# A change to a kernel

A Trainium2 kernel in raw Bass. Each change is traced through the code before it is run; then its result is given, and at the end why.

## The inputs

From the reference program:

~~~python
kernel_name = 'mk_seq_preln_d1_jaxref_r2_fc97ed'
_drawn_inputs = setup_inputs
def setup_inputs(seed: int=0):
    np.random.seed(seed)
    _w = jnp.asarray
    def _L0_attn_setup():
        import jax, jax.numpy as jnp
        import numpy as np
        EPS = 1e-08
        def unit_projection(x):
            f = jnp.fft.fft(x)
            f = f / (jnp.abs(f) + EPS)
            return jnp.fft.ifft(f).real
        def bind(a, b):
            return jnp.fft.ifft(jnp.fft.fft(a) * jnp.fft.fft(b)).real
        def unbind(s, a):
            return jnp.fft.ifft(jnp.fft.fft(s) * jnp.conj(jnp.fft.fft(a))).real
        key = jax.random.key(seed)
        B, S, D = (4, 2048, 512)
        ks = jax.random.split(key, 7)
        scale = 1.0 / np.sqrt(D)
        x = jax.random.normal(ks[0], (B, S, D), dtype=jnp.float32)
        Wq = jax.random.uniform(ks[1], (D, D), jnp.float32, -scale, scale)
        bq = jax.random.uniform(ks[2], (D,), jnp.float32, -scale, scale)
        Wk = jax.random.uniform(ks[3], (D, D), jnp.float32, -scale, scale)
        bk = jax.random.uniform(ks[4], (D,), jnp.float32, -scale, scale)
        Wv = jax.random.uniform(ks[5], (D, D), jnp.float32, -scale, scale)
        bv = jax.random.uniform(ks[6], (D,), jnp.float32, -scale, scale)
        return {'x': x, 'Wq': Wq, 'bq': bq, 'Wk': Wk, 'bk': bk, 'Wv': Wv, 'bv': bv}
    _L0_attn_in = _L0_attn_setup()
    def _L0_ffn_setup():
        import jax, jax.numpy as jnp
        import numpy as np
        DIM = 512
        DEPTH = 7
        PAR = 8
        N_NODES = 2 ** (DEPTH + 1) - 1
        WIDTH = PAR * N_NODES
        key = jax.random.key(seed)
        k1, k2, k3, k4 = jax.random.split(key, 4)
        init_k = float(np.sqrt(1.0 / DIM))
        init_k2 = float(np.sqrt(1.0 / ((DEPTH + 1) * PAR)))
        oldx = jax.random.normal(k1, (4, 1024, DIM), dtype=jnp.float32)
        W_in = jax.random.uniform(k2, (WIDTH, DIM), jnp.float32, -init_k, init_k)
        b_in = jax.random.uniform(k3, (WIDTH,), jnp.float32, -init_k, init_k)
        W_out = jax.random.uniform(k4, (DIM, WIDTH), jnp.float32, -init_k2, init_k2)
        return {'oldx': oldx, 'W_in': W_in, 'b_in': b_in, 'W_out': W_out}
    _L0_ffn_in = _L0_ffn_setup()
    _d = {'L0_attn_x': _L0_attn_in['x'], 'L0_attn_Wq': _L0_attn_in['Wq'], 'L0_attn_bq': _L0_attn_in['bq'], 'L0_attn_Wk': _L0_attn_in['Wk'], 'L0_attn_bk': _L0_attn_in['bk'], 'L0_attn_Wv': _L0_attn_in['Wv'], 'L0_attn_bv': _L0_attn_in['bv'], 'L0_ffn_W_in': _L0_ffn_in['W_in'], 'L0_ffn_b_in': _L0_ffn_in['b_in'], 'L0_ffn_W_out': _L0_ffn_in['W_out']}
    _x0 = _d['L0_attn_x']
    _d['L0_attn_x'] = jax.random.normal(jax.random.fold_in(jax.random.key(seed), 1), (2, 4096, 512), dtype=_x0.dtype)
    del _x0
    return _d
def setup_inputs(seed=0):
    import zlib
    import numpy as np
    out = dict(_drawn_inputs(seed))
    spreads = {}
    factors = {'L0_ffn_b_in': 5.354}
    for name, (base, spread) in spreads.items():
        noise = np.random.default_rng([zlib.crc32(name.encode()), seed]).standard_normal(out[name].shape)
        drawn = base * np.exp(spread * noise) if base else spread * noise
        out[name] = jnp.asarray(drawn.astype(out[name].dtype))
    for name, factor in factors.items():
        out[name] = (out[name] * factor).astype(out[name].dtype)
    return out
~~~

## The kernel

This version passes the check below. Parts that the changes do not touch are left out, as marked.

~~~python
from contextlib import ExitStack
import concourse.bass as bass
from concourse import mybir
P = 128
D = 512
KT = D // P
SEQ = 4096
TOK = 8192
T = 256
J = T // P
NB = TOK // T
SEQ_BLOCKS = SEQ // T
TREES = 8
NODES = 255
INNER = 127
GATHERED = (0, 1, 2)
LEAVES = len(GATHERED)
ROUNDS = ((0, 1, 2),)
ROUND_OF = {g: rnd for rnd, part in enumerate(ROUNDS) for g in part}
COLUMN = {}
for _t in range(TREES):
    for _c in range(1 if _t in GATHERED else 2):
        COLUMN[_t, _c] = len(COLUMN)
DENSE = len(COLUMN)
WIDTH = DENSE * P
ROW, ROW_BIAS, ROW_OUT = 1028, 512, 516
HB = D // 2
QI = D // 4 - 1
INSIDE = [*range(1, QI + 1, 2), *range(2, QI + 1, 2)]
ODDS = (QI + 1) // 2
MIRRORED = ([m for m in INSIDE] + [HB - m for m in INSIDE] + [D - m for m in INSIDE] + [HB + m for m in INSIDE]
            + [0, D // 4, HB, 3 * D // 4])
HALVES = ([D // 4, *range(1, QI + 1)], [0, *(HB - m for m in range(1, QI + 1))],
          [3 * D // 4, *(D - m for m in range(1, QI + 1))], [HB, *(HB + m for m in range(1, QI + 1))])
FOLD_ROWS = [e for part in HALVES for e in part]
EVEN_COLS = HB + 1
COS_EVEN, COS_ODD = slice(0, QI + 2), slice(QI + 2, 2 * QI + 3)
SIN_ODD, SIN_EVEN = slice(2 * QI + 3, 3 * QI + 4), slice(3 * QI + 4, D)
ALU = mybir.AluOpType
ACT = mybir.ActivationFunctionType
F32 = mybir.dt.float32
F16 = mybir.dt.float16
BF16 = mybir.dt.bfloat16
U32 = mybir.dt.uint32
I32 = mybir.dt.int32
AX_X = mybir.AxisListType.X
RMAX = bass.bass_isa.ReduceOp.max
X_SCALE = 2.0 ** 11
LN_EPS = 1e-5
UNIT_EPS = 1e-8
ROOT_DOWN = 2.0 ** -28
ONE_EXP = 1 << 23
LEAST_EXP = 89
TOP = 14
A_DOWN = 2.0 ** -10
OFF_PATH = 2.0 ** 71
HELD = 4
TABLE_SCALE = 2.0 ** 14
IDFT_SCALE = 2.0 / D / TABLE_SCALE
K, V, Q, G_IN, G_OUT = range(5)
GROUPS = 5
PIECES = 4
FOLD_RING = 5
WARM = 30
ARENA = 26392
def build(nc, x, wk, wv, wq, b_kvq, w_in_t, b_in_t, w_out_t, dft, eye, table_hi, table_lo, running_d,
          path_d, flags, keep_d, leaf_rows, leaf_ids, out):
    with ExitStack() as ctx:
        def sb(name, shape, dt=F32):
            return ctx.enter_context(nc.sbuf_tensor(name, shape, dt))
        def sem(name):
            return ctx.enter_context(nc.semaphore(name))
        wf_hi = sb("wf_hi", [P, 3, KT, D], F16)
        wf_lo = sb("wf_lo", [P, 3, KT, D], F16)
        win_mem = sb("win_mem", [P, KT * WIDTH])
        wout_mem = sb("wout_mem", [P, DENSE * D])
        half = KT * WIDTH // 2
        win_hi = win_mem[:, 0:half].bitcast(F16).rearrange("p (k w) -> p k w", k=KT)
        win_lo = win_mem[:, half:].bitcast(F16).rearrange("p (k w) -> p k w", k=KT)
        wout_hi = wout_mem[:, 0:half].bitcast(F16).rearrange("p (m d) -> p m d", d=D)
        wout_lo = wout_mem[:, half:].bitcast(F16).rearrange("p (m d) -> p m d", d=D)
        tab_hi = sb("tab_hi", [P, D], F16)
        tab_lo = sb("tab_lo", [P, D], F16)
        running = sb("running", [P, 2 * P + 3])
        upper, full, row_of = running[:, 0:P], running[:, P:2 * P], running[0:96, 2 * P:2 * P + 3]
        path = sb("path", [P, 2 * P], F16)
        flag = sb("flag", [P, 2])
        keep = sb("keep", [P, NB + 1])
        bias_f = sb("bias_f", [P, KT, 3])
        bias_im0 = sb("bias_im0", [P, 3])
        bias_in = sb("bias_in", [P, 2, TREES])
        thr = sb("thr", [P, TREES])
        eps_s = sb("eps_s", [P, 3])
        eps_sp = sb("eps_sp", [P, J, 3])
        ln_eps = sb("ln_eps", [P, 1])
        root_warm = sb("root_warm", [P, 1])
        s_logit = sb("s_logit", [P, 1])
        s_act = sb("s_act", [P, 1])
        s_out = sb("s_out", [P, 1])
        off = sb("off", [P, 1])
        off_inv = sb("off_inv", [P, 1])
        one = sb("one", [P, 1])
        leaf_id = sb("leaf_id", [P, LEAVES], F16)
        on_leaf = sb("on_leaf", [P, LEAVES, T], F16)
        leaf_row = sb("leaf_row", [P, LEAVES, J], U32)
        leaf_dot = sb("leaf_dot", [P, LEAVES, J])
        leaf_act = sb("leaf_act", [P, LEAVES, J])
        mx = sb("mx", [P, GROUPS, 16])
        top = sb("top", [1, GROUPS])
        mxp = sb("mxp", [P, GROUPS])
        mxa = sb("mxa", [P, GROUPS])
        sc = sb("sc", [P, GROUPS])
        inv = sb("inv", [P, GROUPS])
        arena = sb("arena", [P, ARENA])
        spot = [0]
        def take(words):
            spot[0] += words
            return arena[:, spot[0] - words:spot[0]]
        raw = take(3 * 4 * T).rearrange("p (x c t) -> p x c t", x=3, c=4)
        sq = take(4 * T).rearrange("p (c t) -> p c t", c=4)
        mag = take(3 * 2 * T).rearrange("p (x c t) -> p x c t", x=3, c=2)
        prod = take(8 * T).rearrange("p (m c t) -> p m c t", m=4, c=2)
        cum = take(4 * T).rearrange("p (c t) -> p c t", c=4)
        z_hi = take(2 * T).bitcast(F16).rearrange("p (c t) -> p c t", c=4)
        z_lo = take(2 * T).bitcast(F16).rearrange("p (c t) -> p c t", c=4)
        x1 = take(J * D).rearrange("p (j d) -> p j d", j=J)
        kept = take(J * D).rearrange("p (j d) -> p j d", j=J)
        abs_s = arena[:, spot[0] - 2 * J * D:spot[0]]
        xa = take(J * D).rearrange("p (j d) -> p j d", j=J)
        xr = take(J * D).rearrange("p (j d) -> p j d", j=J)
        xn1 = take(J * D).rearrange("p (j d) -> p j d", j=J)
        xt = take(4 * T).bitcast(F16).rearrange("p (j h k t) -> p j h k t", j=J, h=2, k=KT)
        ffn_spot = spot[0]
        a_hi = take(DENSE * T // 2).bitcast(F16).rearrange("p (m t) -> p m t", m=DENSE)
        a_lo = take(DENSE * T // 2).bitcast(F16).rearrange("p (m t) -> p m t", m=DENSE)
        fetched = take(LEAVES * J * ROW).rearrange("p (g j w) -> p g j w", g=LEAVES, j=J)
        x2t = take(4 * T).bitcast(F16).rearrange("p (j h k t) -> p j h k t", j=J, h=2, k=KT)
        y = fetched[:, LEAVES - 1, :, 0:D]
        xn_pair = sb("xn_pair", [P, J, 2, D], F16)
        odd = sb("odd", [P, J, 2 * QI + 2])
        fold = sb("fold", [P, 4 * QI])
        dec = sb("dec", [P, HELD, T], BF16)
        sp_raw = sb("sp_raw", [96, T])
        sp_den = sb("sp_den", [P, J, 3])
        sp_hat = sb("sp_hat", [P, J, 3])
        sp_kv = sb("sp_kv", [P, 2 * J + 1])
        sp_z = sb("sp_z", [P, J])
        sp_carry = sb("sp_carry", [P, 1])
        carry = sb("carry", [P, 4])
        nb1 = sb("nb1", [P, J])
        st1 = sb("st1", [P, J, 6])
        mv1 = sb("mv1", [P, J, 2])
        rs1 = sb("rs1", [P, J])
        st2 = sb("st2", [P, J, 6])
        mv2 = sb("mv2", [P, J, 2])
        rs2 = sb("rs2", [P, J])
        ffn_mem = arena[:, ffn_spot:ffn_spot + DENSE * D]
        wout_s = ffn_mem
        wnat_s = win_mem[:, 0:6144].rearrange("p (x k d) -> p x k d", x=3, k=KT)
        late = ffn_spot + DENSE * D
        dft_s = arena[:, late:late + 1024].rearrange("p (k f) -> p k f", k=2)
        ident = arena[:, late + 1024:late + 1024 + P]
        ones = arena[:, late + 1024 + P:late + 1024 + 2 * P]
        win_s = wout_mem[:, :]
        w_even = arena[:, 0:3072].rearrange("p (x k d) -> p x k d", x=3, k=2)
        w_odd = arena[:, 3072:6144].rearrange("p (x k d) -> p x k d", x=3, k=2)
        b_nat = sb("b_nat", [P, KT, 3])
        b_pair = sb("b_pair", [P, 2, 2, 3])
        fb_s = sb("fb_s", [P, KT, 3])
        bank_p = [ctx.enter_context(nc.psum_tensor(f"bank_p{n}", [P, D], F32)) for n in range(2)]
        bank_l = [ctx.enter_context(nc.psum_tensor(f"bank_l{n}", [P, D], F32)) for n in range(4)]
        bank_i = [ctx.enter_context(nc.psum_tensor(f"bank_i{n}", [P, D], F32)) for n in range(J)]
        xn2 = [bank_i[j][:, :] for j in range(J)]
        total = [bank_l[2 + j][:, :] for j in range(J)]
        sp_rows = bank_p[1][:, 0:3 * J].rearrange("p (j q) -> p j q", q=3)
        sp_sums = bank_p[1][:, 8:8 + J + 1]
        sp_size = bank_p[1][:, 16:16 + 3 * J].rearrange("p (j q) -> p j q", q=3)
        fold_bank = [*bank_l[0:3], *bank_i]
        const_in = sem("const_in")
        dft_in = sem("dft_in")
        proj_in = [sem(f"proj_in{q}") for q in range(3)]
        win_in = sem("win_in")
        flag_in = sem("flag_in")
        wout_in = sem("wout_in")
        cleared = sem("cleared")
        b_pair_ready = sem("b_pair_ready")
        even_ready = sem("even_ready")
        odd_rows_ready = [sem(f"odd_rows_ready{q}") for q in range(3)]
        fold_full = sem("fold_full")
        biases_scaled = sem("biases_scaled")
        ffn_consts_done = sem("ffn_consts_done")
        fb_full = sem("fb_full")
        fb_copied = sem("fb_copied")
        rows_summed = sem("rows_summed")
        bias_peaks_ready = sem("bias_peaks_ready")
        bias_peak_ready = sem("bias_peak_ready")
        peak_ready = sem("peak_ready")
        bound_full = sem("bound_full")
        grp_all = sem("grp_all")
        grp_step = sem("grp_step")
        scaled = sem("scaled")
        consts_done = sem("consts_done")
        wf_hi_done = sem("wf_hi_done")
        wf_lo_done = sem("wf_lo_done")
        win_hi_done = sem("win_hi_done")
        win_lo_done = sem("win_lo_done")
        wout_hi_done = sem("wout_hi_done")
        wout_lo_done = sem("wout_lo_done")
        x_loaded = sem("x_loaded")
        xr_ready = sem("xr_ready")
# ... lines 211 to 281 left out
        def steps(eng, first, step, last=None):
            first()
            step(0, True, True)
            with eng.Fori(1, NB - 2) as i:
                step(i, True, True)
            step(NB - 2, True, False)
            step(NB - 1, False, False)
            if last is not None:
                last()
        def chunks(flat):
            w = flat.shape[1] // PIECES
            return [flat[:, c * w:(c + 1) * w] for c in range(PIECES)]
        N_CONST = 6
# ... lines 295 to 298 left out
            def transpose(j, dst, done):
                sp.dma_start_transpose(out=dst[:, j].rearrange("p h k t -> p (h k) t"),
                                       in_=xn_pair[:, j].rearrange("p h d -> p (h d)")).then_inc(done, 16)
# ... lines 302 to 335 left out
            def held(value):
                return value if isinstance(value, int) else sp.snap(sp.to_reg(value))
# ... lines 338 to 373 left out
        def _(pe):
# ... lines 375 to 408 left out
            def peaks_in_row(g):
                pe.wait_ge(peak_ready, 2 * (g - G_IN) + 1)
                pe.matmul(bank_l[3][0:1, 0:P], mxp[:, g:g + 1], ident[:, :], start=True, stop=True).then_inc(bound_full, 1)
            def peak_to_all(g):
                pe.wait_ge(peak_ready, 2 * (g - G_IN) + 2)
                pe.matmul(bank_l[3][:, 0:1], ones[0:1, :], top[0:1, g:g + 1], start=True, stop=True).then_inc(bound_full, 1)
# ... lines 415 to 420 left out
            def project(n, q):
                for part, emptied in enumerate((raw_re, raw_im)):
# ... lines 423 to 439 left out
                    last.then_inc(proj_full, 1)
            def logits(i, t, c):
                if c == 0 and t == 0:
                    pe.wait_ge(x2t_ready, 16 * J * (i + 1))
                    if isinstance(i, int) and i == 0:
                        pe.wait_ge(win_hi_done, PIECES)
                        pe.wait_ge(win_lo_done, PIECES)
                        pe.wait_ge(grp_all, GROUPS)
                if c == 0 and t >= 4:
                    pe.wait_ge(a_lo_ready, TREES * i + t - 3)
                elif c == 0 and (not isinstance(i, int) or i):
                    if t < J:
                        pe.wait_ge(y_ready, J * (i - 1) + t + 1)
                    else:
                        pe.wait_ge(leaf_added, LEAVES * i)
                w = COLUMN[t, c] * P
                for k in range(KT):
                    for m, (a, b) in enumerate(((win_hi, 0), (win_hi, 1), (win_lo, 0))):
                        mm = pe.matmul(bank_l[t % 4][:, c * T:(c + 1) * T], a[:, k, w:w + P], x2t[:, :, b, k, :],
                                       start=(c == 0 and k == 0 and m == 0),
                                       stop=((t, c + 1) not in COLUMN and k == KT - 1 and m == 2))
                if (t, c + 1) not in COLUMN:
                    mm.then_inc(logit_full, 1)
            def counts(i, t):
                pe.wait_ge(dec_ready, TREES * i + t + 1)
                for c in range(2):
                    mm = pe.matmul(bank_l[t % 4][:, c * T:(c + 1) * T], path[:, c * P:(c + 1) * P],
                                   dec[:, t % HELD, :], start=False, stop=(c == 1), skip_group_check=True)
                mm.then_inc(count_full, 1)
            def nyquist_rows(n):
                pe.wait_ge(raw_im, 3 * n + 3)
                for j in range(J):
                    mm = pe.matmul(sp_rows[:, j, :], sp_raw[:, j * P:(j + 1) * P], row_of, start=True, stop=True)
                mm.then_inc(sp_rows_full, 1)
            def nyquist_sums(n):
                pe.wait_ge(sp_kv_ready, n + 1)
                pe.matmul(sp_sums[:, 0:3], upper, sp_kv[:, 0:3], start=True, stop=False)
                pe.matmul(sp_sums[:, 0:3], full, sp_kv[:, 2:5], start=False, stop=True).then_inc(sp_sums_full, 1)
            def leaf_rows_of(i, rnd):
                if rnd:
                    pe.wait_ge(leaf_row_ready, len(ROUNDS) * i + rnd)
                for g in ROUNDS[rnd]:
                    pe.wait_ge(leaf_ready, LEAVES * i + g + 1)
                    for j in range(J):
                        mm = pe.matmul(bank_p[0][:, J * g + j:J * g + j + 1], on_leaf[:, g, j * P:(j + 1) * P],
                                       leaf_id[:, g:g + 1], start=True, stop=True)
                mm.then_inc(leaf_row_full, 1)
# ... lines 487 to 501 left out
                                           start=(m == 0 and a is a_hi and w is wout_hi),
                                           stop=(m == DENSE - 1 and a is a_lo))
                if trees[-1] == TREES - 1:
                    mm.then_inc(out_full, 1)
            def transform_back(i):
                n = i + 1
                pe.wait_ge(z_hi_ready, 2 * n + 2)
                pe.wait_ge(z_lo_ready, 2 * n + 2)
                pe.wait_ge(leaf_row_ready, len(ROUNDS) * (i + 1))
                pe.wait_ge(sp_carry_ready, n + 1)
                pe.wait_ge(x2t_ready, 16 * J * (i + 1))
                pe.wait_ge(xn2_kept, J * (i + 1))
                for j in range(J):
                    inverse_transform(j)
            def inverse_transform(j):
                tok = slice(j * P, (j + 1) * P)
                for c, cols in ((0, COS_EVEN), (1, COS_ODD), (2, SIN_EVEN), (3, SIN_ODD)):
                    pairs = [(z_hi[:, c, tok], tab_hi[:, cols]), (z_hi[:, c, tok], tab_lo[:, cols]),
                             (z_lo[:, c, tok], tab_hi[:, cols])]
                    last = products(bank_i[j][:, cols], pairs, None)
                last.then_inc(idft_full, 1)
            def warm_up():
                for _ in range(WARM):
                    pe.matmul(bank_l[3][:, 0:P], ones[:, :], ones[:, :], start=True, stop=True)
            def first():
                pe.wait_ge(cleared, 1)
                warm_up()
                pe.wait_ge(dft_in, 16 * 2)
                fold_tile(K, 0)
                bound_of(K)
                fold_tile(K, 1)
                fold_tile(K, 2)
                bound_of(V)
                bias_fold()
                fold_tile(K, 3)
                for m in range(KT):
                    fold_tile(V, m)
                bound_of(Q)
                pe.wait_ge(xt_ready, 16 * J)
                project(0, K)
                fold_tile(Q, 0)
                fold_tile(Q, 1)
                project(0, V)
                fold_tile(Q, 2)
                fold_tile(Q, 3)
                project(0, Q)
                pe.wait_ge(const_in, 16 * N_CONST)
                nyquist_rows(0)
                pe.wait_ge(win_in, 16 * 3)
                peaks_in_row(G_IN)
                peak_to_all(G_IN)
                nyquist_sums(0)
                pe.wait_ge(z_hi_ready, 2)
                pe.wait_ge(z_lo_ready, 2)
                pe.wait_ge(sp_carry_ready, 1)
                for j in range(J):
                    inverse_transform(j)
            def step(i, attn, nxt):
                n = i + 1
                if attn:
                    project(n, K)
                    project(n, V)
                if isinstance(i, int) and i == 0:
                    peaks_in_row(G_OUT)
                    peak_to_all(G_OUT)
                if attn:
                    project(n, Q)
                logits(i, 0, 0)
                logits(i, 1, 0)
                counts(i, 0)
                if attn:
                    nyquist_rows(n)
                logits(i, 2, 0)
                logits(i, 3, 0)
                counts(i, 1)
                counts(i, 2)
                logits(i, 3, 1)
                logits(i, 4, 0)
                leaf_rows_of(i, 0)
                counts(i, 3)
                logits(i, 4, 1)
                logits(i, 5, 0)
                counts(i, 4)
                logits(i, 5, 1)
                logits(i, 6, 0)
                logits(i, 6, 1)
                logits(i, 7, 0)
                logits(i, 7, 1)
                counts(i, 5)
                counts(i, 6)
                if attn:
                    nyquist_sums(n)
                down(i, 0, range(TREES))
                down(i, 1, range(0, 6))
                if attn:
                    transform_back(i)
                down(i, 1, range(6, TREES))
            steps(pe, first, step)
        @block.scalar
        def _(act):
            def std(n, mv, rs, have, done):
                act.wait_ge(have, J * (n + 1))
                act.activation(rs[:, :], mv[:, :, 1], ACT.Sqrt, bias=ln_eps[:, 0:1],
                               scale=X_SCALE ** -2).then_inc(done, 1)
            def shifted(n):
                act.wait_ge(ln1_shift, n - 1)
                act.wait_ge(xn1_lo_ready, J * n)
                for j in range(J):
                    act.activation(xn1[:, j, :], xa[:, j, :], ACT.Identity, bias=nb1[:, j:j + 1],
                                   scale=rs1[:, j:j + 1]).then_inc(ln1_done, 1)
            def nyquist_size(n):
                act.wait_ge(sp_rows_full, n + 1)
                act.activation(sp_size, sp_rows, ACT.Abs).then_inc(sp_abs_ready, 1)
            def z_high(n):
                act.wait_ge(z_sum, n + 1)
                act.activation(z_hi[:, 0:2, :], prod[:, 0], ACT.Copy).then_inc(z_hi_ready, 1)
                act.activation(z_hi[:, 2:4, :], prod[:, 2], ACT.Copy).then_inc(z_hi_ready, 1)
            def high(n, xn, normalised, done):
                for j in range(J):
                    act.wait_ge(normalised, J * n + j + 1)
                    act.activation(xn_pair[:, j, 0, :], xn[:, j, :], ACT.Copy).then_inc(done, 1)
            def high2(n, j):
                act.wait_ge(ln2_done, J * n + j + 1)
                act.activation(xn_pair[:, j, 0, :], xn2[j], ACT.Copy).then_inc(xn2_hi_ready, 1)
            def keep_row(n, j):
                if not isinstance(n, int) or n:
                    act.wait_ge(leaf_dot_ready, LEAVES * n)
                act.wait_ge(xn2_lo_ready, J * n + j + 1)
                act.activation(kept[:, j, :], xn2[j], ACT.Copy).then_inc(xn2_kept, 1)
            def begin_total(i, j):
                act.wait_ge(a_lo_ready, TREES * i + 7 + j)
                act.activation(total[j], x1[:, j, :], ACT.Copy).then_inc(total_begun, 1)
            def odd_copy(n, j):
                if not isinstance(n, int) or n:
                    act.wait_ge(x1_unfolded, J * (n - 1) + j + 1)
                act.wait_ge(idft_full, J * n + j + 1)
                act.activation(odd[:, j, :], bank_i[j][:, COS_ODD.start:SIN_ODD.stop],
                               ACT.Copy).then_inc(odd_ready, 1)
            def evac_re(n, q):
                act.wait_ge(proj_full, 6 * n + 2 * q + 1)
                for c in range(2):
                    ins = act.activation(raw[:, q, c, :], bank_p[0][:, c * T:(c + 1) * T], ACT.Identity,
                                         bias=bias_f[:, c, q:q + 1])
                ins.then_inc(raw_re, 1)
            def evac_im(n, q):
                act.wait_ge(proj_full, 6 * n + 2 * q + 2)
                if q == 0 and (not isinstance(n, int) or n):
                    act.wait_ge(sp_rows_full, n)
                act.activation(sp_raw[32 * q:32 * q + 1, :], bank_p[1][0:1, 0:T], ACT.Identity,
                               bias=bias_f[0:1, 2, q:q + 1])
# ... lines 652 to 661 left out
            def root(n, q):
                act.wait_ge(ss_ready, 3 * n + q + 1)
                act.activation(mag[:, q], mag[:, q], ACT.Sqrt).then_inc(root_ready, 1)
            def leaf(i, g):
                act.wait_ge(count_full, TREES * i + GATHERED[g] + 1)
                if not isinstance(i, int) or i:
                    act.wait_ge(leaf_row_full, len(ROUNDS) * i)
                act.activation(on_leaf[:, g, :], bank_l[GATHERED[g] % 4][:, T:2 * T], ACT.Relu, bias=one[:, 0:1],
                               scale=off_inv[:, 0:1]).then_inc(leaf_ready, 1)
            def leaf_row_copy(i, rnd):
                act.wait_ge(leaf_row_full, len(ROUNDS) * i + rnd + 1)
                if not isinstance(i, int) or i:
                    for g in ROUNDS[rnd]:
                        act.wait_ge(leaf_fetched[g], 16 * J * i)
                g, n = ROUNDS[rnd][0], len(ROUNDS[rnd])
                act.activation(leaf_row[:, g:g + n, :].rearrange("p g j -> p (g j)"),
                               bank_p[0][:, J * g:J * (g + n)], ACT.Copy).then_inc(leaf_row_ready, 1)
            def leaf_silu(i, g):
                act.wait_ge(leaf_dot_ready, LEAVES * i + g + 1)
                if not isinstance(i, int) or i:
                    act.wait_ge(leaf_added, LEAVES * (i - 1) + g + 1)
                for j in range(J):
                    ins = act.activation(leaf_act[:, g, j:j + 1], leaf_dot[:, g, j:j + 1], ACT.Silu,
                                         bias=fetched[:, g, j, ROW_BIAS:ROW_BIAS + 1], scale=1.0 / X_SCALE)
                ins.then_inc(leaf_act_ready, 1)
            def silu(i, t):
                act.wait_ge(count_full, TREES * i + t + 1)
                for c in [c for c in range(2) if (t, c) in COLUMN]:
                    ins = act.activation(bank_l[t % 4][:, c * T:(c + 1) * T], bank_l[t % 4][:, c * T:(c + 1) * T],
                                         ACT.Silu, bias=bias_in[:, c, t:t + 1], scale=s_logit[:, 0:1])
                ins.then_inc(act_ready, 1)
            def act_high(i, t):
                act.wait_ge(act_ready, TREES * i + t + 1)
                if t == 0 and (not isinstance(i, int) or i):
                    act.wait_ge(out_full, J * i)
                m, wide = COLUMN[t, 0], 1 if t in GATHERED else 2
                act.activation(a_hi[:, m:m + wide, :],
                               bank_l[t % 4][:, 0:wide * T].rearrange("p (c t) -> p c t", c=wide), ACT.Copy,
                               scale=s_act[:, 0:1]).then_inc(a_hi_ready, 1)
            def weight_high(src, dst, g, done):
                act.wait_ge(scaled, g + 1)
                act.activation(dst, src, ACT.Copy, scale=sc[:, g:g + 1]).then_inc(done, 1)
            def fold_high(g):
                q, m = g // KT, g % KT
                act.wait_ge(fold_full, g + 1)
                weight_high(fold_bank[g % FOLD_RING][:, :], wf_hi[:, q, m, :], q, wf_hi_done)
# ... lines 708 to 718 left out
            def abs_rows(src, width, column, pieces):
                if pieces:
                    act.wait_ge(rows_summed, pieces)
                act.activation(abs_s[:, 0:width], src, ACT.Abs, accum_out=column).then_inc(rows_summed, 1)
            def projection_rows(q):
                act.wait_ge(proj_in[q], 16)
                abs_rows(wnat_s[:, q].rearrange("p k d -> p (k d)"), KT * D, mx[:, q, 0:1], q)
            def win_rows(c):
                act.wait_ge(win_in, 16 * 3)
                abs_rows(chunks(win_s)[c], WIDTH, mx[:, G_IN, c:c + 1], 3 + c)
            def wout_rows(c):
                act.wait_ge(wout_in, 16)
                abs_rows(chunks(wout_s)[c], WIDTH, mx[:, G_OUT, c:c + 1], 3 + PIECES + c)
# ... lines 732 to 750 left out
                win_rows(0)
                win_rows(1)
                evac_re(0, V)
                evac_im(0, V)
                square(0, V)
                fold_high(2 * KT + 1)
                root(0, V)
                fold_high(2 * KT + 2)
                win_rows(2)
                fold_high(2 * KT + 3)
                win_rows(3)
                std(1, mv1, rs1, ln1_mv, ln1_std)
                evac_re(0, Q)
                evac_im(0, Q)
                square(0, Q)
                root(0, Q)
                nyquist_size(0)
                win_high(0)
                win_high(1)
                for c in range(PIECES):
                    wout_rows(c)
                act.wait_ge(z_sum, 1)
                act.activation(z_hi[:, 0:2, :], prod[:, 0], ACT.Copy).then_inc(z_hi_ready, 1)
                act.activation(z_hi[:, 2:4, :], prod[:, 2], ACT.Copy).then_inc(z_hi_ready, 1)
                act.wait_ge(xt_ready, 16 * J)
                high(1, xn1, ln1_done, xn1_hi_ready)
                win_high(2)
                win_high(3)
            def step(i, attn, nxt):
                n = i + 1
                odd_copy(i, 0)
                odd_copy(i, 1)
                act.activation(root_warm[:, :], ln_eps[:, :], ACT.Sqrt)
                if attn:
                    evac_re(n, K)
                    evac_im(n, K)
                    square(n, K)
                std(i, mv2, rs2, ln2_mv, ln2_std)
                if attn:
                    evac_re(n, V)
                    evac_im(n, V)
                if attn:
                    act.wait_ge(xt_ready, 16 * J * (n + 1))
                high2(i, 0)
                high2(i, 1)
                keep_row(i, 0)
                keep_row(i, 1)
                if attn:
                    root(n, K)
                    square(n, V)
                    evac_re(n, Q)
                    root(n, V)
                    evac_im(n, Q)
                    square(n, Q)
                if nxt:
                    std(n + 1, mv1, rs1, ln1_mv, ln1_std)
                if attn:
                    root(n, Q)
                if isinstance(i, int) and i == 0:
                    for c in range(PIECES):
                        wout_high(c)
                if isinstance(i, int) and i == 0:
                    act.wait_ge(ffn_consts_done, 1)
                    act.wait_ge(wout_lo_done, PIECES)
                silu(i, 0)
                leaf(i, 0)
                act_high(i, 0)
                silu(i, 1)
                if attn:
                    nyquist_size(n)
                leaf(i, 1)
                act_high(i, 1)
                silu(i, 2)
                leaf(i, 2)
                act_high(i, 2)
                leaf_row_copy(i, 0)
                silu(i, 3)
                act_high(i, 3)
                silu(i, 4)
                if nxt:
                    shifted(n + 1)
                    act.wait_ge(x2t_ready, 16 * J * (i + 1))
                    high(n + 1, xn1, ln1_done, xn1_hi_ready)
                act_high(i, 4)
                silu(i, 5)
                silu(i, 6)
                act_high(i, 5)
                act_high(i, 6)
                silu(i, 7)
                act_high(i, 7)
                begin_total(i, 0)
                begin_total(i, 1)
                if attn:
                    z_high(n)
                leaf_silu(i, 0)
                leaf_silu(i, 1)
                leaf_silu(i, 2)
            steps(act, first, step)
        @block.gpsimd
        def _(pool):
            pool.memset(ones[:, :], 1.0).then_inc(cleared, 1)
            pool.memset(one[:, :], 1.0)
            pool.memset(ln_eps[:, :], LN_EPS * X_SCALE ** -2).then_inc(cleared, 1)
            pool.memset(sp_raw[:, :], 1.0)
            pool.memset(carry[:, :], 0.0)
            pool.memset(sp_kv[:, :], 0.0)
            pool.memset(sp_carry[:, :], 0.0).then_inc(cleared, 1)
            def sum_squares(n, q):
                pool.wait_ge(sq_ready, 3 * n + q + 1)
                pool.tensor_tensor(mag[:, q].rearrange("p c t -> p (c t)"), sq[:, 0:2].rearrange("p c t -> p (c t)"), sq[:, 2:4].rearrange("p c t -> p (c t)"), ALU.add).then_inc(ss_ready, 1)
            def add_eps(n, q):
                pool.wait_ge(consts_done, 1)
                pool.wait_ge(root_ready, 3 * n + q + 1)
                pool.tensor_scalar(mag[:, q], mag[:, q], eps_s[:, q:q + 1], 1.0 / ROOT_DOWN, ALU.add,
                                   ALU.mult).then_inc(den_ready, 1)
            def q_unit(n):
                pool.wait_ge(rinv_ready, 2 * n + 2)
                pool.tensor_tensor(raw[:, Q, 0:2], raw[:, Q, 0:2], mag[:, Q], ALU.mult)
                pool.tensor_tensor(raw[:, Q, 2:4], raw[:, Q, 2:4], mag[:, Q], ALU.mult).then_inc(q_hat_ready, 1)
            def bind(n):
                pool.wait_ge(k_hat_ready, n + 1)
                kr, ki, vr, vi = raw[:, K, 0:2], raw[:, K, 2:4], raw[:, V, 0:2], raw[:, V, 2:4]
                if not isinstance(n, int) or n:
                    pool.wait_ge(z_hi_ready, 2 * n)
                    pool.wait_ge(z_lo_ready, 2 * n)
                pool.tensor_tensor(prod[:, 0], kr, vr, ALU.mult)
                pool.tensor_tensor(prod[:, 1], ki, vi, ALU.mult)
                pool.tensor_tensor(prod[:, 2], kr, vi, ALU.mult)
                pool.tensor_tensor(prod[:, 3], ki, vr, ALU.mult).then_inc(bound, 1)
            def unbind(n):
                pool.wait_ge(cum_ready, n + 1)
                pool.wait_ge(q_hat_ready, n + 1)
                qr, qi, sr, si = raw[:, Q, 0:2], raw[:, Q, 2:4], cum[:, 0:2], cum[:, 2:4]
                pool.tensor_tensor(prod[:, 0], sr, qr, ALU.mult).then_inc(z_prod, 1)
                pool.wait_ge(z_prod, 4 * n + 1)
                pool.tensor_tensor(prod[:, 1], si, qi, ALU.mult).then_inc(z_prod, 1)
                pool.wait_ge(z_prod, 4 * n + 2)
                pool.tensor_tensor(prod[:, 2], si, qr, ALU.mult).then_inc(z_prod, 1)
                pool.wait_ge(z_prod, 4 * n + 3)
                pool.tensor_tensor(prod[:, 3], sr, qi, ALU.mult).then_inc(z_prod, 1)
            def z_sums(n):
                pool.wait_ge(z_prod, 4 * n + 4)
                pool.tensor_tensor(prod[:, 0], prod[:, 0], prod[:, 1], ALU.add)
                pool.tensor_tensor(prod[:, 2], prod[:, 2], prod[:, 3], ALU.subtract).then_inc(z_sum, 1)
            def z_low(n, h):
                pool.wait_ge(z_sum, n + 1)
                pool.wait_ge(z_hi_ready, 2 * n + h + 1)
                part = slice(2 * h, 2 * h + 2)
                pool.tensor_tensor(z_lo[:, part], prod[:, 2 * h], z_hi[:, part], ALU.subtract).then_inc(z_lo_ready, 1)
            def first():
                for q in (V, Q):
                    pool.wait_ge(proj_in[q], 16)
                    pool.tensor_tensor(w_odd[:, q], wnat_s[:, q, 0:2], wnat_s[:, q, 2:4],
                                       ALU.subtract).then_inc(odd_rows_ready[q], 1)
                sum_squares(0, K)
                add_eps(0, K)
                sum_squares(0, V)
                sum_squares(0, Q)
                add_eps(0, Q)
                q_unit(0)
            def held(value):
                return value if isinstance(value, int) else pool.snap(pool.to_reg(value))
            def fetch(i, g):
                known, added, stored = held(len(ROUNDS) * i + ROUND_OF[g] + 1), held(LEAVES * i), held(16 * J * i)
                pool.wait_ge(consts_done, 1)
                pool.wait_ge(leaf_row_ready, known)
                if not isinstance(i, int) or i:
                    pool.wait_ge(leaf_added, added)
                    if g == LEAVES - 1:
                        pool.wait_ge(y_stored, stored)
# ... lines 921 to 943 left out
        def _(dve):
# ... lines 945 to 960 left out
            def next_stats(n):
                dve.wait_ge(x_loaded, 16 * (n + 1))
                stats(n, xa, st1, mv1, ln1_stat, ln1_mv)
# ... lines 964 to 969 left out
            def low_of(n, j, xn, have, done):
                dve.wait_ge(have, J * n + j + 1)
                dve.tensor_tensor(xn_pair[:, j, 1, :], xn[:, j, :], xn_pair[:, j, 0, :],
                                  ALU.subtract).then_inc(done, 1)
            def low(n, xn, have, done):
                for j in range(J):
                    low_of(n, j, xn, have, done)
# ... lines 977 to 983 left out
            def low2(n):
                for j in range(J):
                    dve.wait_ge(xn2_hi_ready, J * n + j + 1)
                    dve.tensor_tensor(xn_pair[:, j, 1, :], xn2[j], xn_pair[:, j, 0, :],
                                      ALU.subtract).then_inc(xn2_lo_ready, 1)
# ... lines 989 to 994 left out
            def stats2(n):
                dve.wait_ge(x1_ready, J * n + J)
                stats(n, x1, st2, mv2, ln2_stat, ln2_mv)
            def q_inverse(n, h):
                dve.wait_ge(den_ready, 2 * n + 2)
                dve.reciprocal(mag[:, Q, h], mag[:, Q, h]).then_inc(rinv_ready, 1)
# ... lines 1001 to 1005 left out
            def kv_inverse(n, h):
                dve.wait_ge(kv_den_ready, n + 1)
                dve.reciprocal(mag[:, V, h], mag[:, V, h]).then_inc(kv_rinv_ready, 1)
# ... lines 1009 to 1014 left out
            def nyquist_den(n):
                dve.wait_ge(sp_abs_ready, n + 1)
                dve.tensor_tensor(sp_den[:, :, :], sp_size, eps_sp[:, :, :], ALU.add).then_inc(sp_den_ready, 1)
            def nyquist_inverse(n):
                dve.wait_ge(sp_den_ready, n + 1)
                dve.reciprocal(sp_den[:, :, :], sp_den[:, :, :]).then_inc(sp_inv_ready, 1)
            def nyquist_unit(n):
                dve.wait_ge(sp_inv_ready, n + 1)
                dve.tensor_tensor(sp_hat[:, :, :], sp_rows, sp_den[:, :, :], ALU.mult).then_inc(sp_hat_ready, 1)
# ... lines 1024 to 1033 left out
            def nyquist_carry(n):
                dve.wait_ge(sp_z_ready, n + 1)
                dve.tensor_scalar(sp_carry[:, :], sp_sums[:, J:J + 1], sp_carry[:, 0:1], keep[:, bass.ds(n + 1, 1)],
                                  ALU.add, ALU.mult).then_inc(sp_carry_ready, 1)
# ... lines 1038 to 1060 left out
            def act_low(i, t):
                dve.wait_ge(a_hi_ready, TREES * i + t + 1)
                wide = 1 if t in GATHERED else 2
                m = slice(COLUMN[t, 0], COLUMN[t, 0] + wide)
                dve.scalar_tensor_tensor(out=a_lo[:, m, :],
                                         in0=bank_l[t % 4][:, 0:wide * T].rearrange("p (c t) -> p c t", c=wide),
                                         scalar=s_act[:, 0:1], in1=a_hi[:, m, :], op0=ALU.mult,
                                         op1=ALU.subtract).then_inc(a_lo_ready, 1)
            def leaf_dots(i, g):
                dve.wait_ge(leaf_fetched[g], 16 * J * (i + 1))
                dve.wait_ge(xn2_kept, J * (i + 1))
                if not isinstance(i, int) or i:
                    dve.wait_ge(leaf_act_ready, LEAVES * (i - 1) + g + 1)
                for j in range(J):
                    row = fetched[:, g, j, 0:D]
                    ins = dve.scalar_tensor_tensor(out=row, in0=row, scalar=1.0, in1=kept[:, j, :], op0=ALU.mult,
                                                   op1=ALU.mult, accum_out=leaf_dot[:, g, j:j + 1])
                ins.then_inc(leaf_dot_ready, 1)
            def leaf_add(i, g):
                dve.wait_ge(leaf_act_ready, LEAVES * i + g + 1)
                if g:
                    dve.wait_ge(leaf_added, LEAVES * i + g)
                else:
                    dve.wait_ge(total_begun, J * (i + 1))
                for j in range(J):
                    to = y[:, j, :] if g == LEAVES - 1 else total[j]
                    ins = dve.scalar_tensor_tensor(out=to, in0=fetched[:, g, j, ROW_OUT:ROW_OUT + D],
                                                   scalar=leaf_act[:, g, j:j + 1], in1=total[j], op0=ALU.mult,
                                                   op1=ALU.add)
                ins.then_inc(leaf_added, 1)
# ... lines 1091 to 1117 left out
            def result(i, j):
                dve.wait_ge(out_full, J * i + j + 1)
                dve.wait_ge(leaf_added, LEAVES * (i + 1))
                dve.scalar_tensor_tensor(out=y[:, j, :], in0=bank_l[j][:, :], scalar=s_out[:, 0:1], in1=y[:, j, :],
                                         op0=ALU.mult, op1=ALU.add).then_inc(y_ready, 1)
            def even_rows(q):
                dve.wait_ge(proj_in[q], 16)
                dve.tensor_tensor(w_even[:, q], wnat_s[:, q, 0:2], wnat_s[:, q, 2:4], ALU.add).then_inc(even_ready, 1)
            def peak_of(g, n):
                dve.tensor_reduce(mxp[:, g:g + 1], mx[:, g, 0:n], AX_X, ALU.max).then_inc(peak_ready, 1)
            def peak_row(g):
                dve.wait_ge(bound_full, 3 + 2 * (g - G_IN) + 1)
                dve.tensor_reduce(top[0:1, g:g + 1], bank_l[3][0:1, 0:P], AX_X, ALU.max).then_inc(peak_ready, 1)
# ... lines 1131 to 1156 left out
            def win_low(c):
                weight_low(chunks(win_s)[c], chunks(win_hi.rearrange("p k w -> p (k w)"))[c],
                           chunks(win_lo.rearrange("p k w -> p (k w)"))[c], G_IN, win_hi_done, c + 1, win_lo_done)
# ... lines 1160 to 1228 left out
                fold_low(1)
                scale_group(V)
                fold_low(2)
                dve.wait_ge(fb_full, 1)
                fb = bank_p[0][:, 0:6 * KT].rearrange("p (f s q) -> p f s q", s=2, q=3)
                dve.tensor_copy(fb_s[:, 0:2, :], fb[:, 0:2, 0, :])
                dve.tensor_copy(fb_s[:, 2:4, :], fb[:, 2:4, 1, :]).then_inc(fb_copied, 1)
                dve.wait_ge(fb_copied, 1)
                dve.tensor_copy(fb_s[0:1, 2, :], fb[0:1, 2, 0, :]).then_inc(fb_copied, 1)
                even_rows(Q)
                fold_low(3)
                fold_low(4)
                scale_group(Q)
                dve.wait_ge(fb_copied, 2)
                bias_constants()
                fold_low(5)
                fold_low(6)
                fold_low(7)
                dve.wait_ge(win_in, 16 * 3)
                dve.tensor_reduce(mx[:, G_IN, PIECES:PIECES + 1], bias_in[:, :, :].rearrange("p c t -> p (c t)"), AX_X,
                                  ALU.max, apply_absolute_value=True).then_inc(bias_peak_ready, 1)
                dve.wait_ge(x_loaded, 16 * 2)
                stats(1, xa, st1, mv1, ln1_stat, ln1_mv)
                fold_low(2 * KT)
                fold_low(2 * KT + 1)
                kv_denominator(0)
                kv_inverse(0, 0)
                kv_inverse(0, 1)
                fold_low(2 * KT + 2)
                fold_low(2 * KT + 3)
                k_scale(0)
                first_bind()
                running_sum(0)
                q_inverse(0, 0)
                q_inverse(0, 1)
                dve.wait_ge(bias_peak_ready, 1)
                dve.wait_ge(rows_summed, 3 + PIECES)
                peak_of(G_IN, PIECES + 1)
                peak_row(G_IN)
                scale_group(G_IN)
                nyquist_den(0)
                nyquist_inverse(0)
                nyquist_unit(0)
                nyquist_bind(0)
                win_low(0)
                win_low(1)
                first_unbind()
                normalise(1, xa, xn1, mv1, rs1, ln1_std, ln1_rstd, ln1_done)
                dve.wait_ge(const_in, 16 * N_CONST)
                carries(0)
                nyquist_unbind(0)
                nyquist_carry(0)
                first_z_low()
                low(1, xn1, xn1_hi_ready, xn1_lo_ready)
                win_low(2)
                win_low(3)
                dve.wait_ge(rows_summed, 3 + 2 * PIECES)
                peak_of(G_OUT, PIECES)
                peak_row(G_OUT)
                scale_group(G_OUT)
                feed_forward_constants()
            def step(i, attn, nxt):
                n = i + 1
                begun = not isinstance(i, int) or i > 0
                residual_of(i, 0)
                residual_of(i, 1)
                stats2(i)
                if begun:
                    leaf_add(i - 1, 0)
                normalise2(i)
                low2(i)
                if begun:
                    leaf_add(i - 1, 1)
                    leaf_add(i - 1, 2)
                    result(i - 1, 0)
                    result(i - 1, 1)
                if nxt:
                    next_stats(n + 1)
                if attn:
                    kv_denominator(n)
                    kv_inverse(n, 0)
                decide(i, 0)
                if attn:
                    kv_inverse(n, 1)
                    k_scale(n)
                if isinstance(i, int) and i == 0:
                    for c in range(PIECES):
                        wout_low(c)
                decide(i, 1)
                decide(i, 2)
                act_low(i, 0)
                if attn:
                    nyquist_den(n)
                decide(i, 3)
                act_low(i, 1)
                if attn:
                    nyquist_inverse(n)
                    q_inverse(n, 0)
                act_low(i, 2)
                decide(i, 4)
                if attn:
                    q_inverse(n, 1)
                    nyquist_unit(n)
                act_low(i, 3)
                if nxt:
                    scale_and_shift(n + 1)
                if attn:
                    running_sum(n)
                    nyquist_bind(n)
                if nxt:
                    low_of(n + 1, 0, xn1, xn1_hi_ready, xn1_lo_ready)
                decide(i, 5)
                decide(i, 6)
                act_low(i, 4)
                decide(i, 7)
                if nxt:
                    low_of(n + 1, 1, xn1, xn1_hi_ready, xn1_lo_ready)
                act_low(i, 5)
                if attn:
                    carries(n)
                act_low(i, 6)
                act_low(i, 7)
                if attn:
                    nyquist_unbind(n)
                    nyquist_carry(n)
                leaf_dots(i, 0)
                leaf_dots(i, 1)
                leaf_dots(i, 2)
            def last():
                for g in range(LEAVES):
                    leaf_add(NB - 1, g)
                result(NB - 1, 0)
                result(NB - 1, 1)
            steps(dve, first, step, last)
def constants():
    import numpy as np
    k = np.concatenate([np.arange(0, HB, 2), np.arange(1, HB, 2)])
    n = np.array(FOLD_ROWS[:HB])
    ang = 2 * np.pi * ((n[:, None] * k[None, :]) % D) / D
    fwd = np.concatenate([np.cos(ang), -np.sin(ang)], 1)
    fwd[:, HB] = np.where(n % 2 == 0, 1.0, -1.0)
    fwd[P, P:HB] = 0.0
    inside, even, odd = INSIDE, k[:P], k[P:]
    def angles(f, m):
        return 2 * np.pi * ((f[:, None] * np.asarray(m)[None, :]) % D) / D
    ends = [0, D // 4]
    cos_even = np.cos(angles(even, [*inside, *ends]))
    cos_even[0] *= 0.5
    back = np.concatenate([cos_even, np.cos(angles(odd, [*inside, 0])), -np.sin(angles(odd, [D // 4, *inside])),
                           -np.sin(angles(even, inside))], 1) * TABLE_SCALE
    hi = back.astype(np.float16)
    lo = (back - hi.astype(np.float64)).astype(np.float16)
    running = np.zeros((P, 2 * P + 3), np.float32)
    running[:, 0:P] = np.triu(np.full((P, P), 0.5 * TABLE_SCALE))
    running[:, P:2 * P] = 0.5 * TABLE_SCALE
    for q in (Q, K, V):
        running[32 * q, 2 * P + q] = 1.0
    path = np.zeros((P, 2 * P), np.float16)
    for node in range(NODES):
        col = node if node < INNER else node + 1
        at, rights = node, 0
        while at:
            up = (at - 1) // 2
            right = at == 2 * up + 2
            path[up, col] = 1.0 if right else -1.0
            rights += right
            at = up
        path[INNER, col] = -rights
    path[INNER, INNER] = -1.0
    flags = np.zeros((P, 2), np.float32)
    flags[1:, 0] = 1.0
    flags[INNER, 1] = 1.0
    keep = np.ones((P, NB + 1), np.float32)
    keep[:, ::SEQ_BLOCKS] = 0.0
    return {"dft": fwd.astype(np.float32), "eye": np.eye(P, dtype=np.float32), "table_hi": hi, "table_lo": lo, "running": running,
            "path": path, "flags": flags, "keep": keep}
def leaf_tables(w_in, b_in, w_out):
    import numpy as np
    rows = np.zeros((LEAVES, P, ROW), np.float32)
    for g, t in enumerate(GATHERED):
        nodes = slice(t * NODES + INNER, (t + 1) * NODES)
        rows[g, :, 0:D] = w_in[nodes][:, MIRRORED]
        rows[g, :, ROW_BIAS] = b_in[nodes]
        rows[g, :, ROW_OUT:ROW_OUT + D] = w_out[MIRRORED][:, nodes].T
    ids = np.arange(P)[:, None] + P * np.arange(LEAVES)[None, :]
    return rows.reshape(LEAVES * P, ROW), ids.astype(np.float16)
def kernel(L0_attn_x, L0_attn_Wq, L0_attn_bq, L0_attn_Wk, L0_attn_bk, L0_attn_Wv, L0_attn_bv, L0_ffn_W_in,
           L0_ffn_b_in, L0_ffn_W_out):
    import numpy as np
    import concourse.bacc as bacc
    from concourse.bass_utils import run_bass_kernel_spmd
    def tile_columns(b):
        return np.ascontiguousarray(np.asarray(b).reshape(D)[FOLD_ROWS].reshape(KT, P).T)
    def padded(w):
        return np.insert(w, INNER, 0, axis=-1)
    def dense(w):
        return np.concatenate([w[:, t, c * P:(c + 1) * P] for t, c in COLUMN], 1)
    x = np.asarray(L0_attn_x)
    arrays = {
        "x": np.ascontiguousarray(x.reshape(TOK, D)[:, MIRRORED]),
        "wk": np.ascontiguousarray(np.asarray(L0_attn_Wk)[FOLD_ROWS][:, MIRRORED]),
# ... lines 1430 to 1441 left out
    aps = [nc.dram_tensor(f"in_{name}", a.shape, mybir.dt.from_np(a.dtype), kind="ExternalInput").ap()
           for name, a in arrays.items()]
    out = nc.dram_tensor("out", (TOK, D), F32, kind="ExternalOutput").ap()
# ... lines 1445 to 1450 left out
~~~

## The check

Each version is built for the chip and then run in the instruction-level simulator with its race detector on. The run must end, and the outputs must be finite and agree with the reference within bounds. A version can fail by a data race, a semaphore race, a deadlock, NaN or inf, wrong values, a read of memory that it has not written, or a refusal by the build. The simulator fills memory that was never written with NaN and refuses most reads of bytes that still belong to an earlier tile. The race detector takes semaphore waits and drains, with what follows from them, as order. Queue order serves between TensorE's matmuls and transposes, except in the row-tile case below; on another engine it does not order a compute instruction's write after an earlier compute instruction's read, whatever the distance. It also counts as data races, when nothing orders them, two engines on one PSUM bank and 32-partition quadrant, reads included; two matmuls from different row tiles of one tiling mode into one bank and quadrant; and two Pool instructions in which different Q7 cores both read or both write the same 16 partitions, the cores being counted from each operand's start partition. A wait on an engine's compute instruction covers its earlier compute instructions. Most reads of SBUF or PSUM bytes last written under another tensor's name are refused, padding included.

## Change 1, to the kernel above

~~~diff
--- before.py
+++ after.py
@@ -13,9 +13,9 @@
 TREES = 8
 NODES = 255
 INNER = 127
-GATHERED = (0, 1, 2)
+GATHERED = (0, 1)
 LEAVES = len(GATHERED)
-ROUNDS = ((0, 1, 2),)
+ROUNDS = ((0, 1),)
 ROUND_OF = {g: rnd for rnd, part in enumerate(ROUNDS) for g in part}
 COLUMN = {}
 for _t in range(TREES):
@@ -62,7 +62,7 @@
 PIECES = 4
 FOLD_RING = 5
 WARM = 30
-ARENA = 26392
+ARENA = 25320
 def build(nc, x, wk, wv, wq, b_kvq, w_in_t, b_in_t, w_out_t, dft, eye, table_hi, table_lo, running_d,
           path_d, flags, keep_d, leaf_rows, leaf_ids, out):
     with ExitStack() as ctx:
@@ -134,6 +134,7 @@
         a_hi = take(DENSE * T // 2).bitcast(F16).rearrange("p (m t) -> p m t", m=DENSE)
         a_lo = take(DENSE * T // 2).bitcast(F16).rearrange("p (m t) -> p m t", m=DENSE)
         fetched = take(LEAVES * J * ROW).rearrange("p (g j w) -> p g j w", g=LEAVES, j=J)
+        take(728)
         x2t = take(4 * T).bitcast(F16).rearrange("p (j h k t) -> p j h k t", j=J, h=2, k=KT)
         y = fetched[:, LEAVES - 1, :, 0:D]
         xn_pair = sb("xn_pair", [P, J, 2, D], F16)
@@ -572,10 +573,10 @@
                 if attn:
                     nyquist_rows(n)
                 logits(i, 2, 0)
+                logits(i, 2, 1)
                 logits(i, 3, 0)
                 counts(i, 1)
                 counts(i, 2)
-                logits(i, 3, 1)
                 logits(i, 4, 0)
                 leaf_rows_of(i, 0)
                 counts(i, 3)
@@ -821,7 +822,6 @@
                 leaf(i, 1)
                 act_high(i, 1)
                 silu(i, 2)
-                leaf(i, 2)
                 act_high(i, 2)
                 leaf_row_copy(i, 0)
                 silu(i, 3)
@@ -844,7 +844,6 @@
                     z_high(n)
                 leaf_silu(i, 0)
                 leaf_silu(i, 1)
-                leaf_silu(i, 2)
             steps(act, first, step)
         @block.gpsimd
         def _(pool):
@@ -1299,7 +1298,6 @@
                 low2(i)
                 if begun:
                     leaf_add(i - 1, 1)
-                    leaf_add(i - 1, 2)
                     result(i - 1, 0)
                     result(i - 1, 1)
                 if nxt:
@@ -1353,7 +1351,6 @@
                     nyquist_carry(n)
                 leaf_dots(i, 0)
                 leaf_dots(i, 1)
-                leaf_dots(i, 2)
             def last():
                 for g in range(LEAVES):
                     leaf_add(NB - 1, g)
~~~

### Trace

1. The diff, hunk by hunk.
 - `GATHERED`, `ROUNDS`: three gathered trees become two. This alters `LEAVES`, `COLUMN`, `DENSE`, `WIDTH` and the shapes of `win_mem`, `wout_mem`, `on_leaf`, `leaf_row`, `a_hi`, `a_lo`, `fetched` and `y`.
 - `ARENA`: 26392 to 25320 words.
 - `take(728)`: unnamed words between `fetched` and `x2t`.
 - PE `step`: `logits(i, 2, 1)` added after `logits(i, 2, 0)`; `logits(i, 3, 1)` removed. Touches `bank_l[2]`, `bank_l[3]`, `logit_full`.
 - ACT `step`: `leaf(i, 2)` and `leaf_silu(i, 2)` removed (`leaf_ready`, `leaf_act_ready`).
 - DVE `step`: `leaf_add(i - 1, 2)` and `leaf_dots(i, 2)` removed (`leaf_added`, `leaf_dot_ready`).

2. Shapes. `COLUMN` gives one column each to t = 0, 1 and two each to t = 2..7: 2 + 12 = 14, so `DENSE` = 14 and `WIDTH` = 1792. `win_mem` is 4·1792 = 7168 words and `wout_mem` 14·512 = 7168. `half` is 3584 words = 7168 fp16, which splits as 4·1792 and as 14·512. `win_s` has 7168 words, and its four chunks are 1792 wide, equal to the `WIDTH` that `abs_rows` uses; `abs_s` holds 2048. `wnat_s` needs 6144 of 7168. These all fit.

3. SBUF space. The two weight buffers grow by 512 words each, +4096 bytes per partition. The arena shrinks by 1072 words, −4288 bytes, and `on_leaf` by 512 bytes. The total falls, so no new shortage arises.

4. Arena layout. The takes through `xt` sum to 15872 = `ffn_spot`. `a_hi` and `a_lo` take 1792 each, to 19456. `fetched` takes 2·2·1028 = 4112, to 23568. The pad goes to 24296, and `x2t` takes 1024, to 25320 = `ARENA`. The view is exactly in bounds.
 Staging: `wout_s` is 15872..23040, `dft_s` to 24064, `ident` to 24192, `ones` 24192..24320. `ones` therefore overlaps the first 24 words of `x2t`.

5. Question: can the `x2t` transposing DMA overwrite `ones` before its last printed read? That read is `peak_to_all(G_OUT)` in PE step 0, `ones[0:1, :]`. DVE's `first` runs `peak_row(G_OUT)` then `scale_group(G_OUT)`. The body of `scale_group` is left out, but it is the consumer of `peak_to_all`'s result, signalled on `bound_full`. Only afterwards does DVE reach `low2(0)`, whose `xn2_lo_ready` completes the `xn_pair` that the transpose reads. If `scale_group` waits on `bound_full`, the chain is matmul, DVE wait, `low2`, DMA. The printed lines show no earlier writer of `x2t`. The overlap gives no finding.

6. Other staging reuse. `a_hi` and `a_lo` lie over `wout_s`. ACT waits `ffn_consts_done` and `act.wait_ge(wout_lo_done, PIECES)` before its first `act_high`, so the staged weights have been consumed. `fetched` lies over the rest of `wout_s` and part of `dft_s`; `fetch` waits `consts_done` and `leaf_row_ready`, and the latter follows the step 0 counts. These close.

7. Leaf counters, LEAVES = 2. Per step, `leaf_ready` rises by 2 (`leaf` 0 and 1), and `leaf_rows_of(i, 0)` waits up to 2i + 2. `leaf_row_copy` copies `bank_p[0][:, 0:4]` into 2·2 columns. `leaf_dots`, `leaf_silu` and `leaf_add` each run for g = 0, 1. In `leaf_add(·, 1)`, g equals `LEAVES - 1`, so it writes `y`, which is row part 0:512 of group 1, while it reads 516:1028. `result` waits `leaf_added` ≥ 2(i + 1). The removed calls match their waits.

8. Tree 2 on PE. `logits` puts the increment under `if (t, c + 1) not in COLUMN`. For t = 2, `(2, 1)` is now in `COLUMN`, so `logits(i, 2, 0)` does not increment and the new `logits(i, 2, 1)` does. Only c = 0, k = 0, m = 0 has `start`; the Trainium skill's PSUM page says that this clears the written-bits of the whole bank in the quadrants written. The c = 1 half therefore begins by overwriting. That is sound.

9. Tree 3 on PE: is the second half still computed? t = 3 is not in `GATHERED`, so `(3, 1)` is in `COLUMN`, in the new version as in the old. The new order in `step` is: `logits` 0,0; 1,0; counts 0; (nyquist); `logits` 2,0; 2,1; 3,0; counts 1; counts 2; `logits` 4,0; leaf rows; counts 3; `logits` 4,1; 5,0; counts 4; and so on. No `logits(i, 3, 1)` remains anywhere. `logits(i, 3, 0)` sees `(3, 1)` in `COLUMN` and takes no `mm.then_inc(logit_full, 1)`; its group also never gets `stop`.

10. Counting `logit_full` in step 0: `logits(0,0,0)` gives 1, `logits(0,1,0)` 2, `logits(0,2,1)` 3. The next increment is on `logits(0,4,1)`, which stands behind `counts(0, 3)` in the PE queue.
 `counts(0, 3)` does `pe.wait_ge(dec_ready, TREES * i + t + 1)`, that is 4. `dec_ready` comes from `decide`, whose body is left out. `decide(0, 3)` is the fourth; it must take tree 3's logits from `bank_l[3]`, and `logit_full` is the only completion signal of `logits`, one per tree. On that count it needs 4.

11. Following the queues. DVE: `decide` 0, 1, 2 pass with `logit_full` at 1, 2, 3; `act_low(0, 0)` passes once ACT has done `act_high(0, 0)`; then `decide(0, 3)` stops. PE: `logits(0, 4, 0)` needs `a_lo_ready` ≥ 1, which has arrived; `leaf_rows_of(0, 0)` needs `leaf_ready` 1 and 2, which follow counts 0 and 1; then `counts(0, 3)` stops on `dec_ready` 3 < 4. ACT passes `silu(0, 2)`, `act_high(0, 2)` may wait for nothing but itself, `leaf_row_copy` passes, and `silu(0, 3)` stops on `count_full` 3 < 4. No other engine increments `logit_full` in the printed lines.

12. Were `decide` somehow to go on without that signal, tree 3's second half would hold no logits, only counts, and the values would be wrong. The wait is met first.

13. Weighing. Shapes, arena bounds and leaf counters close; the `ones`/`x2t` overlap appears ordered. The lost `logits(i, 3, 1)` leaves `logit_full` at 3 in step 0, with the next increment behind a PE wait that depends on the fourth decision. PE, DVE and ACT are expected to stop there on every schedule. The forecast is a deadlock in the first step.

Verdict before the run: it deadlocks (chance of passing: 2 in 100).

### Result

The version deadlocked.

~~~text
DeadlockException: Deadlock detected!
simulate(): machine quiescent with 52 timeline(s) still parked — deadlock:
  core 0 I-2584: parked on SemWait { wait: SyncWait { sync_type: semaphore, id: 192, ant_name: Some("count_full"), wait_mode: sem_ge_imm, wait_value: Some(4), wait_reg: None }, receive_overhead_ns: 8 }
  core 0 I-3120: parked on SemWait { wait: SyncWait { sync_type: semaphore, id: 152, ant_name: Some("rinv_ready"), wait_mode: sem_ge_imm, wait_value: Some(4), wait_reg: None }, receive_overhead_ns: 35 }
  core 0 I-3647: parked on SemWait { wait: SyncWait { sync_type: semaphore, id: 189, ant_name: Some("logit_full"), wait_mode: sem_ge_imm, wait_value: Some(4), wait_reg: None }, receive_overhead_ns: 7 }
[cut]
~~~

## Trying a fix

Steps 9 to 11 found this fault. The waits for `count_full` 4 and `logit_full` 4 are tree 3's, and `rinv_ready` 4 likely stalls behind them. The repair must restore `logits(i, 3, 1)` before `counts(i, 3)`; its former place after `counts(i, 2)` serves.

~~~diff
--- before.py
+++ after.py
@@ -578,4 +578,5 @@
                 counts(i, 1)
                 counts(i, 2)
+                logits(i, 3, 1)
                 logits(i, 4, 0)
                 leaf_rows_of(i, 0)
~~~

Tree 3 again fills both halves of `bank_l[3]` and signals once, so `logit_full` reaches 8 per step and `decide(i, 3)` can pass before `counts(i, 3)` is needed. The leaf counters and the arena bounds close at two leaves. What remains is the reuse of `ones` by `x2t`, and left-out code that may still assume three leaves or the old widths. These risks look small. Chance of passing: 85 in 100.

The patched version passed the check.

The run confirms that the one restored line cures the fault; the patched version was not run on a chip. It adds no order beyond what tree 3 needs and gives up only the deletion of that line, while two gathered trees, the new arena and `logits(i, 2, 1)` stay. Directly after `logits(i, 3, 0)` would be another place. That `rinv_ready` stalls behind tree 3's waits was marked as likely and was not tested alone.

## Why change 1 failed

The rule comes from the code: in `logits`, the increment stands under `if (t, c + 1) not in COLUMN: mm.then_inc(logit_full, 1)`, so a tree of two columns signals only from its c = 1 call. Before the change, tree 3's call for that column stood between `counts(i, 2)` and `logits(i, 4, 0)`, ahead of the PE wait in `counts(i, 3)`. The same semaphore cycle would hang a chip (not run).

The trace in hindsight. The forecast was right, and by the real cause: steps 9 to 11 decided it. Step 1 errs on a detail without effect: `y` keeps its shape, since `fetched[:, LEAVES - 1, :, 0:D]` is J by D per partition for either value of `LEAVES`, and only its place moves. Steps 10 and 11 rested on the left-out body of `decide`; the parked `logit_full` wait supports the inference. Step 5 rested on the left-out `scale_group`, and step 6 on left-out consumers; the patched version keeps the same arena layout, and its pass shows no fault there in the simulator. Step 12's wrong values remain not run.

To carry over. When a tree moves between gathered and dense, check that each entry of `COLUMN` has its `logits` call, since the increment of `logit_full` sits on the tree's last column and a missing call for that column starves its waiters.
